# A change to a kernel

A Trainium2 kernel in raw Bass. Each change is traced through the code before it is run; then its result is given, and at the end why.

## The inputs

From the reference program:

~~~python
kernel_name = 'mk_xattn_seq_d4_seqx_r8_592f67'
~~~

The reference program's inputs, by name, type and shape:

~~~text
x: float32 [32, 64, 256]
ctx_2048: float32 [32, 64, 256]
mask_BxS2_ik0: int32 [32, 64]
mask_BxS2_bf1: bool [32, 64]
L0_xattn_ln1_scale: float32 [256]
L0_xattn_ln1_offset: float32 [256]
L0_xattn_wq1: float32 [256, 2048]
L0_xattn_bq1: float32 [2048]
L0_xattn_wk1: float32 [256, 2048]
L0_xattn_bk1: float32 [2048]
L0_xattn_wv1: float32 [256, 2048]
L0_xattn_bv1: float32 [2048]
L0_xattn_wo1: float32 [2048, 256]
L0_xattn_bo1: float32 [256]
L0_xattn_bias_k1: float32 [1, 1, 16, 128]
L0_xattn_bias_v1: float32 [1, 1, 16, 128]
L0_xattn_ln2_scale: float32 [256]
L0_xattn_ln2_offset: float32 [256]
L0_xattn_wq2: float32 [256, 2048]
L0_xattn_bq2: float32 [2048]
L0_xattn_wk2: float32 [256, 2048]
L0_xattn_bk2: float32 [2048]
L0_xattn_wv2: float32 [256, 2048]
L0_xattn_bv2: float32 [2048]
L0_xattn_wo2: float32 [2048, 256]
L0_xattn_bo2: float32 [256]
L0_xattn_bias_k2: float32 [1, 1, 16, 128]
L0_xattn_bias_v2: float32 [1, 1, 16, 128]
L0_xattn_ln_mlp_scale: float32 [256]
L0_xattn_ln_mlp_offset: float32 [256]
L0_xattn_w_fc1: float32 [256, 1024]
L0_xattn_b_fc1: float32 [1024]
L0_xattn_w_fc2: float32 [1024, 256]
L0_xattn_b_fc2: float32 [256]
L1_xattn_q_w: float32 [256, 256]
L1_xattn_q_b: float32 [256]
L1_xattn_kv_w: float32 [256, 512]
L1_xattn_kv_b: float32 [512]
L1_xattn_out_w: float32 [256, 256]
L1_xattn_out_b: float32 [256]
L1_xattn_postnorm_w: float32 [256]
L1_xattn_mlp_w1: float32 [256, 1024]
L1_xattn_mlp_b1: float32 [1024]
L1_xattn_mlp_w2: float32 [1024, 256]
L1_xattn_mlp_b2: float32 [256]
L2_xattn_ln1_w: float32 [256]
L2_xattn_ln1_b: float32 [256]
L2_xattn_q_w: float32 [256, 256]
L2_xattn_q_b: float32 [256]
L2_xattn_k_w: float32 [256, 256]
L2_xattn_k_b: float32 [256]
L2_xattn_v_w: float32 [256, 256]
L2_xattn_v_b: float32 [256]
L2_xattn_cproj_w: float32 [256, 256]
L2_xattn_cproj_b: float32 [256]
L2_xattn_ln2_w: float32 [256]
L2_xattn_ln2_b: float32 [256]
L2_xattn_fc_w: float32 [256, 1024]
L2_xattn_fc_b: float32 [1024]
L2_xattn_proj_w: float32 [1024, 256]
L2_xattn_proj_b: float32 [256]
L3_xattn_Wg: float32 [32, 64]
L3_xattn_bg: float32 [32]
L3_xattn_Wtheta: float32 [32, 64]
L3_xattn_btheta: float32 [32]
L3_xattn_Wphi: float32 [32, 64]
L3_xattn_bphi: float32 [32]
L3_xattn_Wz: float32 [64, 32]
L3_xattn_bz: float32 [64]
L3_xattn_gamma: float32 [64]
L3_xattn_beta: float32 [64]
~~~

## The kernel

This version passes the check below. Parts that the changes do not touch are left out, as marked.

~~~python
import math
from contextlib import ExitStack
import numpy as np
import concourse.bass as bass
from concourse import mybir
from concourse.alu_op_type import AluOpType as ALU
F32 = mybir.dt.float32
F32R = mybir.dt.float32r
I32 = mybir.dt.int32
U8 = mybir.dt.uint8
BF16 = mybir.dt.bfloat16
ACT = mybir.ActivationFunctionType
AX = mybir.AxisListType
P = 128
NB, SEQ, D = 32, 64, 256
TOK = NB * SEQ
TILES = TOK // P
KT = D // P
FF = 4 * D
FT = FF // P
CH = 512
NCH = TOK // CH
# ... lines 23 to 27 left out
NHP = H0 // 2
UPP = 2 * NCH
# ... lines 30 to 61 left out
def build(nc, wpack, ctxT, ctx_tok, x_in, mask1, mask2, cols_in, rows_in, vb_in, out, spill):
    ctx = ExitStack()
    with ctx:
        def sb(name, cols, dt=F32):
            return ctx.enter_context(nc.sbuf_tensor(name, [P, cols], dt))
        def semaphore(name):
            return ctx.enter_context(nc.semaphore(name))
# ... lines 69 to 77 left out
        def cut(t, k):
            return t.rearrange("p (k n) -> p k n", k=k)
# ... lines 80 to 91 left out
        split_arena = sb("split_arena", 4096, F32R)
# ... lines 93 to 96 left out
        ps = ctx.enter_context(nc.psum_tensor("ps", [P, 8, 512], F32))
# ... lines 98 to 104 left out
        def col(name, j=0, n=1):
            a = COLS[name][0] + j
            return cols[:, a:a + n]
        def row(name):
            return rows[:, ROWS.index(name), :]
        ident = col("ident", 0, P)
        s_cols, s_rows, s_ctx, s_raw, s_vb, s_mask, s_spill, s_back, s_out = (
            semaphore("s_" + s) for s in "cols rows ctx raw vb mask spill back out".split())
# ... lines 113 to 116 left out
        def split3(e, dst, lhs, rhs, start, stop):
            for n, (a, b) in enumerate(((0, 0), (0, 1), (1, 0))):
                last = e.matmul(dst, lhs[a], rhs[b], start=start and n == 0, stop=stop and n == 2,
                                skip_group_check=True)
# ... lines 121 to 155 left out
        def piece_act(e, n, nth, k):
            a = slice(k * PACK // F_PIECES, (k + 1) * PACK // F_PIECES)
            e.wait_ge(s_raw, n * 16 + 16)
            e.activation(W[n % 2][0][:, a], raw[:, a], ACT.Copy).then_inc(f_hi.sem, 1)
        def piece_dve(e, n, nth, k):
            a = slice(k * PACK // F_PIECES, (k + 1) * PACK // F_PIECES)
            e.wait_ge(f_hi.sem, f_hi.at(nth * F_PIECES + k))
            e.tensor_tensor(W[n % 2][1][:, a], raw[:, a], W[n % 2][0][:, a].bitcast(F32), ALU.subtract).then_inc(f_lo.sem, 1)
            if k == F_PIECES - 1:
                e.wait_ge(f_lo.sem, piece(nth, k))
                e.wait_ge(w_lo.sem, w_lo.at(n - 1))
                e.sem_inc(w_lo.sem, 1)
        def piece(nth, k):
            return f_lo.at((nth - 4) * F_PIECES + k)
        def split_dve(e, n, b, nth, pair=False):
# ... lines 171 to 200 left out
        def context_act(e):
            e.wait_ge(s_ctx, 16)
            for k in range(KT):
                e.activation(cT[0][:, k, :], ctxraw[:, k, :], ACT.Copy).then_inc(c_hi.sem, 1)
# ... lines 205 to 220 left out
        class Parts:
            def __init__(self, pe, act, dve, pool):
                self.pe, self.act, self.dve, self.pool = pe, act, dve, pool
        class Norm:
# ... lines 225 to 234 left out
            def split(self, e, c, l=0):
                e.wait_ge(self.s["lo"].sem, self.s["lo"].at(l * (NCH * KT) + c * KT + (KT - 1)))
            def dve(self, e, c, l=0):
                self.dve_stats(e, c, l)
                self.dve_x(e, c, l)
# ... lines 240 to 283 left out
            def dve_lo(self, e, c, l=0):
                for k in range(KT):
                    e.wait_ge(self.s["hi"].sem, self.s["hi"].at((l * NCH + c) * KT + k))
                    e.tensor_tensor(hT[1][:, k, bass.ds(c * CH, CH)], tn[:, k, :],
                                                      hT[0][:, k, bass.ds(c * CH, CH)].bitcast(F32), ALU.subtract).then_inc(self.s["lo"].sem, 1)
            def pool(self, e, c, row=None, l=0):
                self.pool_pow(e, c, l)
                self.pool_row(e, c, row, l)
            def pool_pow(self, e, c, l=0):
                g = l * NCH + c
                if self.kind != "none":
                    e.wait_ge(self.s["var"].sem, self.s["var"].at(g))
                    e.tensor_tensor(r0, vare, minus_half, ALU.pow).then_inc(self.s["pow"].sem, 1)
            def pool_row(self, e, c, row, l=0):
                g = l * NCH + c
                if row is not None:
                    e.wait_ge(self.s["x"].sem, self.s["x"].at(g))
                    settled(e)
                    xs = x_sb[:, bass.ds(c * TPC, TPC), :]
                    e.tensor_tensor(xs, xs, each(row, TPC), ALU.add).then_inc(self.x_plus.sem, 1)
            def pe(self, e, c, banks, l=0):
                g = l * NCH + c
                e.wait_ge(self.s["x"].sem, self.s["x"].at(g))
                e.wait_ge(self.s["ev"].sem, self.s["ev"].at(g * KT - 1))
                for k in range(KT):
                    for j in range(TPC):
                        ins = e.transpose(ps[:, banks[k], j * P:(j + 1) * P], xn[:, j, k * P:(k + 1) * P], ident)
                    ins.then_inc(self.s["T"].sem, 1)
# ... lines 312 to 316 left out
            def act(self, e, c, banks, l=0):
                for part in range(2 * KT):
                    self.act_part(e, c, banks, part, l)
            def act_part(self, e, c, banks, part, l=0):
# ... lines 321 to 327 left out
                else:
                    e.wait_ge(s["ev"].sem, s["ev"].at(g * KT + k))
                    e.activation(hT[0][:, k, bass.ds(c * CH, CH)], tn[:, k, :], ACT.Copy).then_inc(s["hi"].sem, 1)
# ... lines 331 to 342 left out
        BQ, BK, BV, BS, BT, BO, BW = 0, 1, 2, (3, 4), 5, 6, 7
# ... lines 344 to 348 left out
        class Step:
# ... lines 350 to 356 left out
            def pack(self, w):
                n = self.l * NHP + w
                return w_lo.at(n if self.i is None else self.i * 2 + n)
        def pe_step(e, z):
            t = z.t
            if z.live(0):
# ... lines 363 to 365 left out
                e.wait_ge(A["kb"].sem, z.at(A["kb"], 0))
# ... lines 367 to 372 left out
            if z.i is None and t in NORM_STEP:
                e.wait_ge(A["pt"].sem, z.at(A["pt"], -2))
                norm0.pe(e, NORM_STEP[t], NB0_HEAD, z.l)
            if z.live(1):
                u = t + 1
                w, c, hd = u // UPP, u % UPP // 2, u % 2
                if u % UPP == 0:
                    e.wait_ge(w_lo.sem, z.pack(w))
# ... lines 381 to 392 left out
            if z.live(-1):
                b = (t - 1) % 2
                e.wait_ge(A["nrm"].sem, z.at(A["nrm"], -1))
                e.wait_ge(A["pt"].sem, z.at(A["pt"], -2))
# ... lines 397 to 413 left out
            if z.live(-1):
                u = t - 1
                e.wait_ge(A["pt"].sem, z.at(A["pt"], -1))
# ... lines 417 to 438 left out
        def act_step(e, z):
# ... lines 440 to 447 left out
            if z.live(1):
                u = t + 1
                b = u % 2
                if u % UPP == 0:
                    e.wait_ge(w_lo.sem, z.pack(u // UPP))
# ... lines 453 to 456 left out
                e.activation(ks[b][:, :, 0:SEQ], cut(ps[:, BK, :], BPC), ACT.Identity, bias=head_col(u, 1)).then_inc(A["ke"].sem, 1)
            if z.live(-1):
# ... lines 459 to 463 left out
                e.activation(pts[u % 2][SEQ:P, :, SEQ:P], src[:, :, SEQ:P], ACT.Copy).then_inc(A["pt"].sem, 1)
# ... lines 465 to 470 left out
        def dve_step(e, z):
            t = z.t
            if z.live(1):
                u = t + 1
                if u % UPP == 0:
                    e.wait_ge(w_lo.sem, z.pack(u // UPP))
                e.wait_ge(A["S"].sem, z.at(A["S"], -1))
                e.tensor_copy(ks[u % 2][:, :, SEQ:KEYS0], each(head_col(u, 2), BPC)).then_inc(A["kb"].sem, 1)
# ... lines 479 to 486 left out
            if z.live(-4):
# ... lines 488 to 493 left out
                e.tensor_tensor(xs, cut(ps[:, BW, :], 2), xs, ALU.add).then_inc(A["acc"].sem, 1)
# ... lines 495 to 514 left out
        def run_units(e, step, l, head, tail):
            lead, turn, drain = 5, 2 * UPP, 4
# ... lines 517 to 523 left out
            for t in range(lead + trips * turn, UNITS + drain):
# ... lines 525 to 561 left out
        def nothing(e, t=None):
# ... lines 563 to 585 left out
        def out_row(l):
            return rows[:, bass.ds(l, 1), :].rearrange("p a d -> p (a d)")
        def pool_attend(e):
# ... lines 589 to 593 left out
            e.tensor_tensor(xs, xs, each(row("bo1"), TPC), ALU.add).then_inc(norm0.x_plus.sem, 1)
# ... lines 595 to 610 left out
            return run
        M = dict(zip("W1 W2".split(), stages("pe", 2, "m_W1 m_W2")))
        M |= zip("gel gh".split(), stages("act", 2, "m_gel m_gh"))
# ... lines 614 to 622 stand in the diff
            pack = (2 * NHP, 2 * NHP + 3, 2 * NHP + 6)[which]
            w1 = [w.rearrange("p (q k n) -> p q k n", k=KT, n=D) for w in W[pack % 2]]
            w2 = [cut(w, FT) for w in W[(pack + 1) % 2]]
            base = x_sb if residual is None else residual
# ... lines 627 to 641 left out
            def dve(e, c, first, last):
                if first and which == 0:
                    split_dve(e, pack + 1, (pack + 1) % 2, 3)
                for f in range(FT):
                    g = c * FT + f
# ... lines 647 to 652 stand in the diff
                        {"stats": n.dve_stats, "x": n.dve_x, "lo": n.dve_lo}[part](e, m, turn)
                    if last and seam is not None and f in (2, 4, 6):
                        piece_dve(e, seam, nth, f // 2 - 1)
                e.wait_ge(s["W2"].sem, s["W2"].at(c * FT + (FT - 1)))
                e.wait_ge(xr.sem, xr.at(c + x0))
                rt = base[:, bass.ds(c * TPC, TPC), :]
                e.tensor_tensor(x_sb[:, bass.ds(c * TPC, TPC), :],
                                              ps[:, 2:4, :].rearrange("p b (t d) -> p (b t) d", d=D), rt, ALU.add).then_inc(s["res"].sem, 1)
                if last and seam is not None:
                    piece_dve(e, seam, nth, F_PIECES - 1)
            @by_chunks
            def act(e, c, first, last):
                if first and which == 0:
                    split_act(e, pack + 1, (pack + 1) % 2, 3, False)
                for f in range(FT):
                    g = c * FT + f
                    e.wait_ge(s["W1"].sem, s["W1"].at(g))
                    e.wait_ge(s["gl"].sem, s["gl"].at(g - 2))
# ... lines 671 to 677 stand in the diff
                        e.wait_ge(s["W1"].sem, s["W1"].at((NCH - 1) * FT + f))
                        piece_act(e, seam, nth, f // 2)
            @by_chunks
            def pool(e, c, first, last):
# ... lines 682 to 695 stand in the diff
                    ins = split3(e, ps[:, f % 2, :], [w[:, f // 2, k, f % 2 * P:(f % 2 + 1) * P] for w in w1],
                                 [x[:, k, bass.ds(c * CH, CH)] for x in hT], k == 0, k == KT - 1)
                ins.then_inc(s["W1"].sem, 1)
            def start(e):
                norm.split(e, 0, l)
                e.wait_ge(w_lo.sem, w_lo.at(pack))
                up(e, 0, 0)
                up(e, 0, 1)
            @by_chunks
# ... lines 705 to 710 stand in the diff
                    elif not last:
                        norm.split(e, c + 1, l)
                        up(e, c + 1, 0)
                    if first and which == 0 and f == 0:
                        e.wait_ge(w_lo.sem, w_lo.at(pack + 1))
                    if first and which and f % 2 == 0:
                        e.wait_ge(f_lo.sem, piece(2 * which + 3, f // 2))
                    e.wait_ge(s["gl"].sem, s["gl"].at(c * FT + f))
                    if f == 0:
                        e.wait_ge(s["res"].sem, s["res"].at(c - 1))
                    for j in range(TPC):
                        ins = split3(e, ps[:, 2 + j // 2, j % 2 * D:(j % 2 + 1) * D],
# ... lines 723 to 728 stand in the diff
                        e.wait_ge(s["W1"].sem, s["W1"].at(NCH * FT - 1))
                        e.sem_inc(w_used.sem, 1)
                if last:
                    e.wait_ge(s["W2"].sem, s["W2"].at(NCH * FT - 1))
                    e.sem_inc(w_used.sem, 1)
            return s, start, Parts(pe, act, dve, pool)
        G = H1 // 2
# ... lines 736 to 741 stand in the diff
                self.at, self.number, self.emptied, self.ahead, self.bank = {}, {}, {}, {}, {}
                self.total = {self.ON_ACT: 0, self.ON_DVE: 0}
                self.newest = {}
# ... lines 745 to 754 stand in the diff
                        if use[0] != "norm":
                            self.number[use] = len(self.number) + 1
# ... lines 757 to 763 stand in the diff
            NU = NB // UB
            UH = HT // SEQ // UB
            NS = KT * UB
            NH = NB * SEQ // HT
            pack = 2 * NHP + 2 + 3 * (layer - 1)
# ... lines 769 to 777 stand in the diff
                arena, [2 * KT * 4 * P, G * P, 2 * G * P, 2 * 2 * 4 * D, NB // 4 * SEQ // 2, KT * HT, 2 * KT * 4 * nk] + [UB * KT * SEQ] * 2)
            raw_mask = t[:, 0:NB // 4 * SEQ].bitcast(I32) if own else arena[:, ARENA - P:].bitcast(U8)
            kv = [cut(a, KT) for a in carve(split_arena[:, 8 * D:], [KT * 4 * P] * 2)]
            qz = [cut(a, 8) for a in carve(qz, [KT * 4 * P] * 2)]
# ... lines 782 to 786 left out
            pt = cut(pt, G)
            maskb = maskb.bitcast(BF16)
            pick = carve(small[:, 72:72 + 2 * PW], [PW] * 2)
            sel32, sel, spare = small[:, 168:172], small[:, 172:174].bitcast(BF16), small[:, 174:175]
# ... lines 791 to 793 left out
            asp = [[cut(split_arena[:, (2 * r + i) * D:(2 * r + i + 1) * D], KT) for i in range(2)] for r in range(2)]
            slots = Slots()
            slots.put(-1, ("q", 0), ("kc", 0), *([("kh", 0)] if own else []))
            slots.put(0, ("v", 0, 0), ("row",), *([("v", 0, 1)] if own else [("q", 1)]))
            for u in range(NU + 2):
# ... lines 799 to 801 left out
                if own:
# ... lines 803 to 808 left out
                    if more and r in (2, 3):
                        slots.put(u, ("v", nh, r - 2))
                    if u in (2, 3):
                        slots.put(u, ("norm", norm, NCH - 1, u - 2))
# ... lines 813 to 828 stand in the diff
            def out_of(use):
                if use[0] == "norm":
                    return use[1].s["ev"].sem, use[1].s["ev"].at(use[2] * KT + use[3])
                return (A_out if use[0] in slots.ON_ACT else V_out), slots.emptied[use]
            def bank_of(use):
                return ps[:, slots.bank[use], :]
            def weights(e, k):
                e.wait_ge(f_lo.sem, piece(nth_pack - 1, k))
# ... lines 837 to 843 stand in the diff
                    use[1].pe_half(e, use[2], slots.bank[use], use[3])
                    return
                h = use[1] if use[0] != "row" else None
                if use[0] in ("q", "kc", "kh"):
# ... lines 848 to 857 left out
                elif use[0] == "v":
                    if h == 0:
                        weights(e, 2)
                    if own:
                        e.wait_ge(kv_done, h + 1)
                    for m in range(2):
                        r = use[2] * 2 + m
                        i = h * nv + r
                        for k in range(KT):
                            if own:
                                lhs = [x[:, k, r * P:(r + 1) * P] for x in kv]
                            else:
                                lhs = [x[:, k, i * P:(i + 1) * P] for x in cT]
# ... lines 871 to 878 left out
                else:
                    e.wait_ge(lo_done, 2 * h + 2 if own else h + 1)
# ... lines 881 to 883 left out
                ins.then_inc(J_in, 1)
            def pe_scores(e, u):
                h, r = u // UH, u % UH
                if r == 0:
                    e.wait_ge(q_mask, h + 1)
                    e.wait_ge(*out_of(("kh" if own else "kc", h)))
                if u == 0:
                    e.wait_ge(mask_ready, layer)
                    e.wait_ge(before.sem, before.at(NCH - 1))
# ... lines 893 to 908 left out
                ins.then_inc(S_done, 1)
            def pe_transpose(e, u):
                e.wait_ge(exp_done, u + 1)
# ... lines 912 to 963 stand in the diff
                if use[0] == "norm":
                    b = (slots.bank[use],) * KT
                    use[1].act_part(e, use[2], b, use[3])
# ... lines 967 to 969 left out
                h, bank = use[1], bank_of(use)
                e.wait_ge(J_in, number[use])
                if use[0] == "q":
                    if h:
                        e.wait_ge(q_mask, h)
                    for m in range(KT):
                        ins = e.activation(qp[:, m, :], bank[:, m * HT:(m + 1) * HT], ACT.Identity, bias=col(qb, m))
                elif use[0] == "v":
                    i = use[2]
                    if h >= 2:
                        e.wait_ge(P_done, (h - 1) * UH)
# ... lines 981 to 987 left out
                else:
                    if h >= 2:
                        e.wait_ge(S_done, (h - 1) * UH)
# ... lines 991 to 994 left out
                ins.then_inc(A_out, 1)
            def load_mask(e):
                for j in range(G // KT):
                    e.dma_start(raw_mask[PW * j:PW * j + 4, :], mask.rearrange("(i b) s -> i (b s)", i=4)).then_inc(s_mask, 16)
            def act(e):
                for use in uses_of[-1]:
                    act_use(e, use)
                e.activation(spare, col("one"), ACT.Exp)
                if own:
                    e.wait_ge(before.sem, before.at(NCH - 1))
                    e.dma_start(spill.rearrange("(t p) d -> p t d", p=P), x_sb).then_inc(s_spill, 16)
                for u in range(NU + 1):
                    if 1 <= u <= NU:
                        e.wait_ge(T_done, u)
                        if u > 1:
                            e.wait_ge(P_done, u - 1)
                        e.activation(pt, ps[:, BT[0]:BT[0] + 2, :].rearrange("p b (g n) -> p (b g) n", n=P), ACT.Copy).then_inc(p_copied, 1)
                    for use in uses_of[u][:1]:
                        act_use(e, use)
# ... lines 1014 to 1035 stand in the diff
                bank = bank_of(use)
                e.wait_ge(J_in, number[use])
                if use[0] == "row":
                    ins = e.tensor_tensor(brow, bank[:, 0:D], row(out_row), ALU.add)
                else:
                    p = use[1]
                    if p % 4 == 0:
                        e.wait_ge(x_bias, 1 + p // 4)
                    ins = e.tensor_tensor(x_sb[:, p, :], bank[:, 0:D], x_sb[:, p, :], ALU.add)
                ins.then_inc(V_out, 1)
            def dve_lo(e, w):
                p, part = (w // 2, slice(w % 2 * SEQ, (w % 2 + 1) * SEQ)) if own else (w, slice(0, P))
                e.wait_ge(hi_done, w + 1)
                e.tensor_tensor(asp[p % 2][1][:, :, part], cut(o[:, 0:KT * UB * SEQ], KT),
                                asp[p % 2][0][:, :, part].bitcast(F32), ALU.subtract).then_inc(lo_done, 1)
            def dve(e):
# ... lines 1052 to 1056 left out
                e.tensor_copy(bvs[0], col(vb, 0, KT)).then_inc(b_split, 1)
                e.wait_ge(b_split, 1)
                e.tensor_tensor(bvs[1], col(vb, 0, KT), bvs[0].bitcast(F32), ALU.subtract).then_inc(b_split, 1)
                e.wait_ge(sel_done, 1)
                e.tensor_copy(sel, sel32)
# ... lines 1062 to 1068 stand in the diff
                        cells = ps[:, 0:G // KT, 0:KT * P].rearrange("p j (g n) -> p j g n", n=nk)
                        e.wait_ge(S_done, u + 1)
                        if u:
                            e.wait_ge(sub_done, u)
                        e.tensor_reduce(mx[u % 2], cells, axis=AX.X, op=ALU.max).then_inc(max_done, 1)
                        e.wait_ge(max_done, u + 1)
                        if u >= 2:
                            e.wait_ge(T_done, u - 1)
# ... lines 1077 to 1087 stand in the diff
                        e.wait_ge(inv_done, w + 1)
                        if w:
                            e.wait_ge(lo_done, w)
                        e.tensor_tensor(o[:, 0:UB * KT * SEQ].rearrange("p (k b n) -> p b k n", b=UB, k=KT),
# ... lines 1092 to 1097 stand in the diff
                        norm.dve_x(e, NCH - 1)
                    if u == 4:
                        norm.dve_lo(e, NCH - 1)
                    step, first = (8, 9) if own else (4, 5)
                    for c in range(NCH - 1):
                        at = first + step * c
                        if u == at:
                            e.wait_ge(*out_of(("out", 4 * c + 3)))
# ... lines 1106 to 1116 stand in the diff
                ins.then_inc(v_zero, 1)
                for h in range(NH):
                    if own:
                        if h:
                            e.wait_ge(*out_of(("v", h - 1, 1)))
# ... lines 1122 to 1128 left out
                        ins.then_inc(kv_done, 1)
                    e.wait_ge(*out_of(("q", h)))
                    if h == 0:
                        e.wait_ge(before.sem, before.at(NCH - 1))
                    if h >= 2:
                        e.wait_ge(S_done, (h - 1) * UH)
# ... lines 1135 to 1137 left out
                    ins.then_inc(q_mask, 1)
                    if h == 0:
                        norm.pool_pow(e, NCH - 1)
                        e.wait_ge(*out_of(("row",)))
                        if own:
                            e.wait_ge(s_spill, 16)
                    if h % 2 == 0:
                        c = h // 2
                        e.wait_ge(norm.s["x"].sem, norm.s["x"].at(c))
                        xs = x_sb[:, c * TPC:(c + 1) * TPC, :]
                        e.tensor_tensor(xs, xs, each(brow, TPC), ALU.add).then_inc(x_bias, 1)
# ... lines 1149 to 1165 stand in the diff
        (z_c,) = (s.phase(16) for s in stages("", 0, "z_c"))
        (z_o,) = (s.phase(NCH) for s in stages("", 0, "z_o"))
        (z_p,) = (s.phase(1) for s in stages("", 0, "z_p"))
        (z_w,) = (s.phase(NCH // 2) for s in stages("", 0, "z_w"))
        s_ct = [semaphore(f"s_ct{b}") for b in range(2)]
# ... lines 1171 to 1183 left out
        def sp_context(e):
            e.wait_ge(mlp2["res"].sem, mlp2["res"].at(0))
# ... lines 1186 to 1190 left out
        def pe_tiles(e):
            e.wait_ge(mlp2["res"].sem, mlp2["res"].at(NCH - 1))
            for t in range(-1, TILES + 3):
# ... lines 1194 to 1213 left out
                if 0 <= u < TILES:
                    e.wait_ge(yT_ok, u + 1)
                    wait(e, wy_ok, u)
                    e.matmul(ps[:, 7, 0:D], col("wz", 0, P)[0:2 * CI, :], yT[u % 2][0:2 * CI, :], start=True, stop=True).then_inc(wy_done, 1)
# ... lines 1218 to 1230 left out
                if 0 <= u < TILES:
                    e.wait_ge(fT_ok, u + 1)
                    wait(e, yT_ok, u)
                    for jh in range(2):
                        for a in range(2):
                            ins = e.matmul(ps[a * CI:(a + 1) * CI, 6, 0:D], gx[u % 4][:, jh, a * CI:(a + 1) * CI],
                                           fT[:, (2 * a + jh) * D:(2 * a + jh + 1) * D], start=jh == 0, stop=jh == 1,
                                           skip_group_check=True)
                    ins.then_inc(Y_done, 1)
        def act_tiles(e):
            for t in range(TILES + 2):
                u = t - 2
                if u >= 0:
                    e.wait_ge(zT_done, u + 1)
                    wait(e, Y_done, u)
                    e.activation(cut(fT, 2), ps[:, 4:6, :], ACT.Copy).then_inc(fT_ok, 1)
# ... lines 1247 to 1255 left out
                if u >= 0:
                    e.wait_ge(Y_done, u + 1)
                    wait(e, wy_done, u - 1)
                    e.activation(yT[u % 2][0:2 * CI, :], ps[0:2 * CI, 6, 0:D], ACT.Copy).then_inc(yT_ok, 1)
# ... lines 1260 to 1269 left out
        def dve_tiles(e):
            for t in range(-1, TILES + 3):
# ... lines 1272 to 1280 left out
                if u < TILES:
# ... lines 1282 to 1285 left out
                    e.tensor_scalar(ph[b][lower, :], ps[upper, 0, 0:D], col("bph")[lower, :], None, ALU.add).then_inc(tp_ok, 1)
                    wait(e, Y_done, u - 3)
                    e.tensor_tensor(gx[u % 4], cut(ps[:, 1, 0:4 * CI], 2), each(row("bg")[:, 0:2 * CI], 2), ALU.add).then_inc(gx_ok, 1)
                u = t - 3
                if u >= 0:
                    e.wait_ge(wy_done, u + 1)
                    e.tensor_scalar(wy[:, u, :], ps[:, 7, 0:D], col("bz"), None, ALU.add).then_inc(wy_ok, 1)
# ... lines 1293 to 1300 left out
            count = [0]
            def then(ins):
                ins.then_inc(z_c.sem, 1)
                e.wait_ge(z_c.sem, z_c.at(count[0]))
                count[0] += 1
            e.wait_ge(z_st, TILES)
# ... lines 1307 to 1321 left out
            for c in range(NCH):
                w, x = wy[:, c * TPC:(c + 1) * TPC, :], x_sb[:, c * TPC:(c + 1) * TPC, :]
                if c % 2 == 0:
                    then(e.tensor_scalar(w, w, zs[8], zs[10], ALU.subtract, ALU.mult))
                    e.scalar_tensor_tensor(x, w, col("bet"), x, ALU.add, ALU.add).then_inc(z_o.sem, 1)
# ... lines 1327 to 1355 left out
        def act_program(e):
            begin(e, "act")
            act_attend(e)
# ... lines 1359 to 1365 stand in the diff
            mlp2_part.act(e)
            act_tiles(e)
        def dve_program(e):
# ... lines 1369 to 1375 left out
            dve_tiles(e)
        def pool_program(e):
            begin(e, "pool")
# ... lines 1379 to 1385 stand in the diff
            pool_tiles(e)
        block = ctx.enter_context(nc.Block())
        block.sync(sp_program)
# ... lines 1389 to 1392 left out
def kernel(**inputs):
# ... lines 1394 to 1420 left out
    vb = np.stack([np.concatenate(p) for p in pairs])
    consts = np.zeros((P, NCOL), np.float32)
    def put(name, *vectors):
        blocks = [a.reshape(-1, P).T if a.ndim == 1 else a for a in vectors]
        block = np.concatenate(blocks, axis=1)
        consts[:block.shape[0], COLS[name][0]:COLS[name][0] + block.shape[1]] = block
    one, nil = np.ones(D, np.float32), np.zeros(D, np.float32)
# ... lines 1428 to 1443 left out
    for name, w in (("bth", "btheta"), ("bph", "bphi"), ("bz", "bz"), ("gam", "gamma"), ("bet", "beta")):
        put(name, np.tile(v[f3 + w], 2)[:, None])
# ... lines 1446 to 1471 left out
    spill = nc.dram_tensor("spill", (TOK, D), F32, kind="Internal").ap()
# ... lines 1473 to 1475 left out
~~~

## The check

Each version is built for the chip and then run in the instruction-level simulator with its race detector on. The run must end, and the outputs must be finite and agree with the reference within bounds. A version can fail by a data race, a semaphore race, a deadlock, NaN or inf, wrong values, a read of memory that it has not written, or a refusal by the build. The simulator fills memory that was never written with NaN and refuses most reads of bytes that still belong to an earlier tile.

## Change 1, to the kernel above

~~~diff
--- before.py
+++ after.py
@@ -614,9 +614,9 @@
         M |= zip("gl res".split(), stages("dve", 2, "m_gl m_res"))
         gelu, resid = arena[:, 0:2 * CH], cut(arena[:, 2 * CH:2 * CH + TILES * D], TILES)
         gelu = cut(gelu, 2)
-        gsp = [[split_arena[:, (2 * b + i) * CH:(2 * b + i + 1) * CH] for i in range(2)] for b in range(2)]
+        gsp = [[split_arena[:, a * CH:(a + 1) * CH] for a in b] for b in ((0, 2), (3, 1))]
         (r_plus,) = stages("pool", 2, "r_plus")
-        def mlp(which, func, norm, nxt, out_row, residual, seam):
+        def mlp(which, func, norm, nxt, out_row, residual, seam, front=None):
             s = {k: v.phase(NCH * (1 if k == "res" else FT)) for k, v in M.items()}
             xr, x0 = (r_plus.phase(NCH), 0) if residual is not None else (norm.x_plus, 2 * NCH if which == 0 else 0)
             l = 2 if which == 0 else 0
@@ -647,6 +647,8 @@
                     e.wait_ge(s["gh"].sem, s["gh"].at(g))
                     e.wait_ge(s["W2"].sem, s["W2"].at(g - 2))
                     e.tensor_tensor(gsp[f % 2][1], gelu[:, f % 2, :], gsp[f % 2][0].bitcast(F32), ALU.subtract).then_inc(s["gl"].sem, 1)
+                    if first and f == 0 and front is not None:
+                        front.last.dve(e)
                     for n, part, m, turn in norm_work("dve", f, c, first):
                         if part == "stats" and not first:
                             e.wait_ge(s["res"].sem, s["res"].at(m))
@@ -671,7 +673,11 @@
                     e.activation(gelu[:, f % 2, :], ps[:, f % 2, :], func, bias=col(f"fb{which}", f)).then_inc(s["gel"].sem, 1)
                     e.wait_ge(s["gel"].sem, s["gel"].at(g))
                     e.wait_ge(s["W2"].sem, s["W2"].at(g - 2))
+                    if first and f == 0 and front is not None:
+                        e.wait_ge(*front.asp_read)
                     e.activation(gsp[f % 2][0], gelu[:, f % 2, :], ACT.Copy).then_inc(s["gh"].sem, 1)
+                    if first and f == 0 and front is not None:
+                        front.last.act(e)
                     for n, part, m, turn in norm_work("act", f, c, first):
                         n.act_part(e, m, banks, part, turn)
                     if last and seam is not None and f % 2:
@@ -682,14 +688,16 @@
                 if first and which == 0:
                     for j in range(1, NCH):
                         norm.pool(e, j, row(out_row), l)
+                if first and which:
+                    norm.pool(e, NCH - 1, norm.row)
                 if residual is not None:
+                    if first:
+                        e.wait_ge(s_back, 16)
                     rt = base[:, bass.ds(c * TPC, TPC), :]
                     settled(e)
                     e.tensor_tensor(rt, rt, each(row(out_row), TPC), ALU.add).then_inc(xr.sem, 1)
-                if not (first and which == 0):
-                    n, m = (norm, NCH - 1) if first else (nxt, c - 1)
-                    if n is not None:
-                        n.pool(e, m, n.row)
+                if not first and nxt is not None:
+                    nxt.pool(e, c - 1, nxt.row)
             def up(e, c, f):
                 e.wait_ge(s["gel"].sem, s["gel"].at(c * FT + (f - 2)))
                 for k in range(KT):
@@ -705,6 +713,8 @@
             def pe(e, c, first, last):
                 for f in range(FT):
                     if first and f == 0:
+                        up(e, 0, 2)
+                    elif first and f == 1:
                         pass
                     elif f + 1 < FT:
                         up(e, c, f + 1)
@@ -723,6 +733,8 @@
                                      [g[:, j * P:(j + 1) * P] for g in gsp[f % 2]],
                                      [w[:, f, :] for w in w2], f == 0 and j % 2 == 0, f == FT - 1)
                     ins.then_inc(s["W2"].sem, 1)
+                    if first and f == 0 and front is not None:
+                        front.last.pe(e)
                     for n, _, m, turn in norm_work("pe", f, c, first):
                         n.pe(e, m, banks, turn)
                     if last and f == FT - 2:
@@ -736,6 +748,8 @@
         PW = 2 * DH1
         HT = CH // 2
         mask_ready = semaphore("mask_ready")
+        class Next:
+            lead = after_act = last = asp_read = None
         class Slots:
             ON_ACT, ON_DVE = ("q", "kc", "kh", "v"), ("out", "row")
             def __init__(self):
@@ -745,10 +759,10 @@
             def put(self, u, *uses):
                 for use in uses:
                     self.at.setdefault(u, []).append(use)
-            def count(self, first, last):
+            def count(self, first, pair, last):
                 for u in range(-1, last):
                     for i, use in enumerate(self.at.get(u, ())):
-                        self.bank[use] = first[i] if u < 0 else (7, 5)[i % 2]
+                        self.bank[use] = first[i] if u < 0 else pair(i, use)
                         self.ahead[use] = self.newest.get(self.bank[use])
                         self.newest[self.bank[use]] = use
                         self.newest[u, self.bank[use]] = use
@@ -757,7 +771,7 @@
                             who = self.ON_ACT if use[0] in self.ON_ACT else self.ON_DVE
                             self.total[who] += 1
                             self.emptied[use] = self.total[who]
-        def narrow(layer, norm, nxt, qb, kb, vb, out_row, mask, before, drain):
+        def narrow(layer, norm, nxt, qb, kb, vb, out_row, mask, before, then):
             own = layer == 1
             nk = 2 * SEQ if own else SEQ
             UB = 1 if own else 2
@@ -769,9 +783,9 @@
             wb = W[pack % 2]
             nth_pack, nth_pool = next(FAST), next(POOLED)
             scale = 1.0 / (DH1 if own else math.sqrt(DH1))
-            BT, BP = (4, 5), 6
-            S_done, T_done, P_done, P_half, J_in, A_out, q_mask, V_out, kv_done = (
-                semaphore(f"h{layer}_{n}") for n in "scores probsT values half filled act_out qmask dve_out keysvalues".split())
+            BT, BP, BJ = (4, 5), (6,) if own else (5, 6), (7, 5) if own else (7, 4)
+            S_done, T_done, P_done, J_in, A_out, q_mask, V_out, kv_done = (
+                semaphore(f"h{layer}_{n}") for n in "scores probsT values filled act_out qmask dve_out keysvalues".split())
             max_done, sub_done, exp_done, p_copied, inv_done, mul_done, hi_done, lo_done, x_bias, sel_done, b_split, v_zero = (
                 semaphore(f"h{layer}_{n}") for n in "max sub exp copied inv mul hi lo xbias sel bsplit vzero".split())
             qz, pt, t, v, maskb, qp, kT, o, inv = carve(
@@ -813,16 +827,19 @@
                     if u >= 14 and u % 8 in (6, 7):
                         slots.put(u, ("norm", nxt, (u - 14) // 8, u % 8 - 6))
                 else:
-                    if u >= 2:
-                        slots.put(u, ("out", u - 2))
                     if more and u:
                         slots.put(u, *([("q", nh)] if r == 0 else []), *([("kc", nh)] if r == 0 or nh == 1 else []),
                                   *([("v", nh, 0)] if r == 1 else []))
-                    if u in (2, 3):
-                        slots.put(u, ("norm", norm, NCH - 1, u - 2))
-                    if u >= 7 and u % 4 == 3 and (u - 7) // 4 < NCH - 1:
-                        slots.put(u, *(("norm", nxt, (u - 7) // 4, k) for k in range(KT)))
-            slots.count((7, 5, 4), NU + 2)
+                    n, c = (norm, NCH - 1) if u < 7 else (nxt, (u - 7) // 4)
+                    early = u == 3 or (u >= 7 and u % 4 == 3 and c < NCH - 1)
+                    if early:
+                        slots.put(u, ("norm", n, c, 0))
+                    if u >= 2:
+                        slots.put(u, ("out", u - 2))
+                    if early:
+                        slots.put(u, ("norm", n, c, 1))
+            slots.count((7, 5, 4) if own else (7, 4),
+                        lambda i, use: BJ[i % 2] if own or not use[0] in ("q", "kc", "v", "out", "norm") else BJ[use[0] in ("kc", "norm")], NU + 2)
             number = slots.number
             n_uses = len(number)
             uses_of = {u: slots.at.get(u, ()) for u in range(-1, NU + 2)}
@@ -837,7 +854,7 @@
             def pe_use(e, u, use):
                 if slots.ahead[use] is not None:
                     e.wait_ge(*out_of(slots.ahead[use]))
-                if slots.bank[use] == BT[1] and 1 <= u <= NU:
+                if slots.bank[use] == BJ[1] and 1 <= u <= NU:
                     e.wait_ge(p_copied, u)
                 bank = bank_of(use)
                 if use[0] == "norm":
@@ -912,52 +929,54 @@
                 if u:
                     e.wait_ge(p_copied, u)
                 for half in range(2):
-                    use = slots.newest.get((u if u else 0, BT[half])) or (slots.newest.get((-1, BT[half])) if u == 0 else None)
+                    use = slots.newest.get((u, BT[half])) or (slots.newest.get((-1, BT[half])) if u == 0 else None)
                     if use is not None:
                         e.wait_ge(*out_of(use))
+                    if BT[half] == BP[0] and u:
+                        e.wait_ge(mul_done, u)
                     for n in range(4):
                         ins = e.transpose(ps[:, BT[half], n * P:(n + 1) * P], t[u % 2][:, 4 * half + n, :], ident)
                 ins.then_inc(T_done, 1)
-            def pe_values(e, u, b):
+            def pe_values(e, u):
                 h, r = u // UH, u % UH
-                if b == 0:
-                    e.wait_ge(p_copied, u + 1)
-                    if u:
-                        e.wait_ge(mul_done, u)
-                    e.wait_ge(*out_of(("v", h, r // 2 if own else 0)))
-                else:
-                    e.wait_ge(P_half, u + 1)
+                e.wait_ge(p_copied, u + 1)
+                if u:
+                    e.wait_ge(mul_done, u)
+                e.wait_ge(*out_of(("v", h, r // 2 if own else 0)))
                 for what in range(2):
                     for k in range(KT):
                         for half in range(2):
-                            for j in range(G // KT):
-                                rows_b = slice(b * nk, (b + 1) * nk)
-                                at = (b * 2 + what) * KT * SEQ + k * SEQ
-                                lhs = (v[h % 2][half][rows_b, r, k * P + j * PW:k * P + (j + 1) * PW] if what == 0
-                                       else pick[half][rows_b, :])
-                                ins = e.matmul(ps[j * PW:(j + 1) * PW, BP, at:at + SEQ], lhs,
-                                               pt[rows_b, j * KT + k, half * SEQ:(half + 1) * SEQ],
-                                               start=half == 0, stop=half == 1, skip_group_check=True)
-                ins.then_inc(P_done if b == UB - 1 else P_half, 1)
+                            for b in range(UB):
+                                for j in range(G // KT):
+                                    rows_b = slice(b * nk, (b + 1) * nk)
+                                    at = what * KT * SEQ + k * SEQ
+                                    lhs = (v[h % 2][half][rows_b, r, k * P + j * PW:k * P + (j + 1) * PW] if what == 0
+                                           else pick[half][rows_b, :])
+                                    ins = e.matmul(ps[j * PW:(j + 1) * PW, BP[b], at:at + SEQ], lhs,
+                                                   pt[rows_b, j * KT + k, half * SEQ:(half + 1) * SEQ],
+                                                   start=half == 0, stop=half == 1, skip_group_check=True)
+                ins.then_inc(P_done, 1)
             def pe(e):
                 e.wait_ge(norm.s["ev"].sem, norm.s["ev"].at((NCH - 1) * KT - 1))
                 for use in uses_of[-1]:
                     pe_use(e, -1, use)
-                for u in range(NU + 2):
+                for u in range(NU + 1):
                     if u < NU:
                         pe_scores(e, u)
                     if 1 <= u <= NU:
                         pe_transpose(e, u - 1)
                     if u == NU:
                         e.wait_ge(sub_done, NU)
-                        drain(e)
-                    behind = list(range(UB)) if 1 <= u <= NU else []
+                        then.lead(e)
                     for i, use in enumerate(uses_of[u]):
-                        if i and behind:
-                            pe_values(e, u - 1, behind.pop(0))
+                        if i == 1 and u:
+                            pe_values(e, u - 1)
                         pe_use(e, u, use)
-                    for b in behind:
-                        pe_values(e, u - 1, b)
+                    if len(uses_of[u]) < 2 and u:
+                        pe_values(e, u - 1)
+            def pe_last(e):
+                for use in uses_of[NU + 1]:
+                    pe_use(e, NU + 1, use)
                 e.wait_ge(J_in, n_uses)
                 e.sem_inc(w_used.sem, 1)
             def act_use(e, use):
@@ -1014,22 +1033,29 @@
                     if u < NU:
                         e.wait_ge(sub_done, u + 1)
                         e.activation(t[u % 2], t[u % 2], ACT.Exp, scale=scale).then_inc(exp_done, 1)
-                    for use in uses_of[u][1:UB]:
+                        if u == NU - 1:
+                            e.activation(spare, col("one"), ACT.Gelu_apprx_tanh)
+                    for use in uses_of[u][1:] if not own else ():
                         act_use(e, use)
-                    if 1 <= u <= NU:
-                        w = u - 1
-                        p, part = (w // 2, slice(w % 2 * SEQ, (w % 2 + 1) * SEQ)) if own else (w, slice(0, P))
-                        e.wait_ge(mul_done, w + 1)
-                        if p >= 2 and part.start == 0:
-                            e.wait_ge(J_in, number["out", p - 2])
-                        e.activation(asp[p % 2][0][:, :, part], cut(o[:, 0:KT * UB * SEQ], KT), ACT.Copy).then_inc(hi_done, 1)
-                    for use in uses_of[u][UB:]:
+                    if 1 <= u < NU:
+                        act_hi(e, u - 1)
+                    for use in uses_of[u][1:] if own else ():
                         act_use(e, use)
-                    if NU - 2 <= u:
+                    if NU - 2 <= u < NU:
                         e.wait_ge(J_in, number["v", NH - 1, nv // 2 - 1])
                         piece_act(e, pack + 2, nth_pack, u - (NU - 2))
+            def act_hi(e, w):
+                p, part = (w // 2, slice(w % 2 * SEQ, (w % 2 + 1) * SEQ)) if own else (w, slice(0, P))
+                e.wait_ge(mul_done, w + 1)
+                if p >= 2 and part.start == 0:
+                    e.wait_ge(J_in, number["out", p - 2])
+                e.activation(asp[p % 2][0][:, :, part], cut(o[:, 0:KT * UB * SEQ], KT), ACT.Copy).then_inc(hi_done, 1)
+            def act_last(e):
+                act_hi(e, NU - 1)
+                piece_act(e, pack + 2, nth_pack, 2)
                 e.wait_ge(J_in, n_uses)
                 piece_act(e, pack + 2, nth_pack, F_PIECES - 1)
+                then.after_act(e)
             def dve_use(e, use):
                 if use[0] not in slots.ON_DVE:
                     return
@@ -1062,7 +1088,7 @@
                 e.wait_ge(s_mask, 16 * 4 * layer)
                 e.tensor_scalar(maskb, raw_mask, 0.0, NEG, ALU.is_equal, ALU.mult).then_inc(mask_ready, 1)
                 e.wait_ge(mask_ready, layer)
-                for u in range(NU + 2):
+                for u in range(NU + 1):
                     if u >= 2:
                         dve_lo(e, u - 2)
                     if u < NU:
@@ -1077,11 +1103,11 @@
                         m4 = mx[u % 2].rearrange("p j (g a) -> p j g a", a=1).to_broadcast([P, G // KT, NS, nk])
                         e.tensor_tensor(t[u % 2].rearrange("p (j k) (b n) -> p j (k b) n", k=KT, n=nk), cells, m4,
                                         ALU.subtract).then_inc(sub_done, 1)
-                    for use in uses_of[u]:
+                    for use in uses_of[u] if own else ():
                         dve_use(e, use)
                     if 1 <= u <= NU:
                         w = u - 1
-                        both = ps[:, BP, 0:UB * 2 * KT * SEQ].rearrange("p (b s k n) -> p b s k n", b=UB, s=2, k=KT)
+                        both = ps[:, BP[0]:BP[0] + UB, 0:2 * KT * SEQ].rearrange("p b (s k n) -> p b s k n", s=2, k=KT)
                         e.wait_ge(P_done, w + 1)
                         e.reciprocal(inv[:, 0:UB * KT * SEQ].rearrange("p (b k n) -> p b (k n)", b=UB, k=KT),
                                      both[:, :, 1, :, :].rearrange("p b k n -> p b (k n)")).then_inc(inv_done, 1)
@@ -1092,6 +1118,8 @@
                                         both[:, :, 0, :, :],
                                         inv[:, 0:UB * KT * SEQ].rearrange("p (b k n) -> p b k n", b=UB, k=KT),
                                         ALU.mult).then_inc(mul_done, 1)
+                    for use in uses_of[u] if not own else ():
+                        dve_use(e, use)
                     if u == 0:
                         norm.dve_stats(e, NCH - 1)
                     if u == 1:
@@ -1106,11 +1134,18 @@
                             nxt.dve_stats(e, c)
                         if u == at + 1:
                             nxt.dve_x(e, c)
-                        if u == at + (7 if own else 3):
+                        if u == at + (7 if own else 3) and u < NU:
                             nxt.dve_lo(e, c)
-                    if NU - 1 <= u:
-                        piece_dve(e, pack + 2, nth_pack, u - (NU - 1))
-                piece_dve(e, pack + 2, nth_pack, 3)
+                    if u == NU - 1:
+                        piece_dve(e, pack + 2, nth_pack, 0)
+            def dve_last(e):
+                dve_lo(e, NU - 1)
+                nxt.dve_lo(e, NCH - 2)
+                piece_dve(e, pack + 2, nth_pack, 1)
+                for use in uses_of[NU + 1]:
+                    dve_use(e, use)
+                for k in (2, 3):
+                    piece_dve(e, pack + 2, nth_pack, k)
             def pool(e):
                 for a in v[0] + v[1]:
                     ins = e.memset(a.rearrange("p m n -> p (m n)"), 0.0)
@@ -1149,17 +1184,27 @@
                     if h == 1:
                         split_pool(e, pack + 1, (pack + 1) % 2, nth_pool, False)
                     if h >= 3 and h % 2 == 1:
-                        nxt.pool(e, (h - 3) // 2, nxt.row)
+                        nxt.pool_pow(e, (h - 3) // 2)
+                    if h >= 4 and h % 2 == 0:
+                        nxt.pool_row(e, h // 2 - 2, nxt.row)
+                nxt.pool_row(e, NCH - 2, nxt.row)
+            then.asp_read = J_in, number["out", TILES - 2]
+            then.last = Parts(pe_last, act_last, dve_last, None)
             return load_mask, Parts(pe, act, dve, pool)
+        next1, next2 = Next(), Next()
         norm1 = Norm("none", 0.0, static_affine("one"))
         mlp0, mlp0_start, mlp0_part = mlp(0, ACT.Gelu, norm0, norm1, "b_fc2", None, 2 * NHP + 2)
         rms1 = Norm("rms", 1e-6, static_affine("rms"))
-        load_mask1, narrow1_part = narrow(1, norm1, rms1, "l1q", "l1k", "l1v", "out_b", mask1, mlp0["res"], lambda e: mlp1_start(e))
+        load_mask1, narrow1_part = narrow(1, norm1, rms1, "l1q", "l1k", "l1v", "out_b", mask1, mlp0["res"], next1)
         norm2 = Norm("layer", 1e-5, static_affine("l2n"))
-        mlp1, mlp1_start, mlp1_part = mlp(1, ACT.Gelu_apprx_tanh, rms1, norm2, "mlp_b2", resid, 2 * NHP + 5)
+        mlp1, mlp1_start, mlp1_part = mlp(1, ACT.Gelu_apprx_tanh, rms1, norm2, "mlp_b2", resid, 2 * NHP + 5, next1)
         norm2m = Norm("layer", 1e-5, static_affine("l2m"), row=row("proj_b"))
-        load_mask2, narrow2_part = narrow(2, norm2, norm2m, "l2q", "l2k", "l2v", "cproj_b", mask2, mlp1["res"], lambda e: mlp2_start(e))
-        mlp2, mlp2_start, mlp2_part = mlp(2, ACT.Gelu_apprx_tanh, norm2m, None, None, None, None)
+        load_mask2, narrow2_part = narrow(2, norm2, norm2m, "l2q", "l2k", "l2v", "cproj_b", mask2, mlp1["res"], next2)
+        mlp2, mlp2_start, mlp2_part = mlp(2, ACT.Gelu_apprx_tanh, norm2m, None, None, None, None, next2)
+        def fetch_residual(e):
+            e.dma_start(resid, spill.rearrange("(t p) d -> p t d", p=P)).then_inc(s_back, 16)
+        next1.lead, next1.after_act = mlp1_start, fetch_residual
+        next2.lead, next2.after_act = mlp2_start, nothing
         F_done, pj_done, zT_done, Y_done, wy_done, z_exp, fT_ok, yT_ok, z_max, z_neg, tp_ok, z_rec, gx_ok, wy_ok, z_st, z_nrm = (
             semaphore(f"z_{n}") for n in
             "F proj probsT Y wy exp fT yT max neg thetaphi rec gx wbias stats norm".split())
@@ -1359,7 +1404,6 @@
             mlp0_part.act(e)
             load_mask1(e)
             narrow1_part.act(e)
-            e.dma_start(resid, spill.rearrange("(t p) d -> p t d", p=P)).then_inc(s_back, 16)
             mlp1_part.act(e)
             load_mask2(e)
             narrow2_part.act(e)
@@ -1379,7 +1423,6 @@
             pool_attend(e)
             mlp0_part.pool(e)
             narrow1_part.pool(e)
-            e.wait_ge(s_back, 16)
             mlp1_part.pool(e)
             narrow2_part.pool(e)
             mlp2_part.pool(e)
~~~

### Trace

1. Hunks in order.
- `gsp` is remapped inside `split_arena`; `mlp` gains `front`.
- DVE, ACT and PE in `mlp` call `front.last` at the first f=0; ACT first waits on `front.asp_read`.
- Pool in `mlp` runs `norm.pool` before the residual add and waits `s_back` there.
- PE issues `up(e, 0, 2)` at f=0 and nothing at f=1.
- `Next` is added, and `count` takes a bank function.
- In layer 2, BT=(4,5), BP=(5,6), BJ=(7,4); `P_half` goes. Layer 1 keeps its banks.
- Layer-2 slots are reordered, and transposes into BP[0] wait `mul_done`.
- `pe_values` does both b at once; the loops lose their last trip to `pe_last`, `act_last` and `dve_last`.
- Pool splits `nxt.pool` into pow and row.
- The residual DMA moves into `fetch_residual`.

2. Does `gsp` hit a live `asp`? In units of 512 columns, gsp[0]=(0:512, 1024:1536) and gsp[1]=(1536:2048, 512:1024). asp[0] is 0:512, asp[1] is 512:1024, and `kv` starts at 2048. TILES=16, so out 14 reads asp[0] and out 15 reads asp[1]. At f=0 ACT writes 0:512 after `e.wait_ge(*front.asp_read)`, which is out 14's J_in. DVE writes 1024:1536, which `asp` never touches. At f=1 DVE writes 512:1024 after `gh` of f=1, and ACT gives that only after `act_last` waited `J_in, n_uses`. Both overlaps are ordered.

3. Do the three moved tails wait in a circle? ACT: gh(0), then `act_hi(NU-1)`, piece 2, `J_in` n_uses, piece 3. DVE: gh(0), gl(0), `dve_lo(NU-1)`, `nxt.dve_lo(2)`, piece 1, out 15, pieces 2 and 3. PE: up 2 after gel(0), piece 0, gl(0), W2 of f=0, out 15. The chain is gh(0) → gl(0) → W2(0) → out 15 → J_in → last piece. hi comes from ACT before its J_in wait, and lo from DVE before its out wait. Piece 0 at PE's f=0 comes from DVE at u=NU-1, with ACT's half at u=NU-2. PE needs piece 1 only at f=2. There is no cycle.

4. Does out 14 arrive before `asp_read` blocks? Layer 2, NU=16: out 14 is at u=16, inside `range(NU + 1)`. It needs lo of tile 14, from DVE step 16, with hi from ACT step 15. Layer 1's out placement is left out, but DVE waits out 4c+3 at u=9, 17, 25, which fits out p at 2p+3: out 14 at 31 and out 15 at 33=NU+1. The order is consistent.

5. Is each W1 product issued once? `start` issues f=0 and 1, f=0 issues 2, f=1 passes, f=2 issues 3. `up(0,2)` waits gel(0), so bank 0 is read before it is overwritten. Banks 0 to 3 held scores; `lead` follows `sub_done, NU`, after DVE's last read of them. The early gelu takes arena 0:512, inside qz, whose last score reads PE completed before W1(0).

6. Layer-2 banks. Slot -1: q→7, kc→4. Slot 0: v→7, row→4, q→7. Slot 2: q→7, kc→4, out→7. Slot 3: v→7, norm→4, out→7, norm→4. Slot 15: norm, out 13, norm. Does bank 4 stay ordered? `pe_use` tests `BJ[1]`, which is 4, and waits p_copied u; transposes(u) wait `newest` of (u,4). For u=0 that is row, whose PE write waited on kc. In bank 5, transposes(u) wait `mul_done, u`, so the product of tile u-1 has been read; values(u) wait p_copied u+1. Bank 6 waits mul_done inside `pe_values`. ACT, DVE and PE thus never meet unordered there.

7. Accumulation in `pe_values`: for each (what, k), half 0 starts and half 1 adds. b picks bank 5 or 6 and j picks a 32-partition quadrant. Could one start clear another open group? The Trainium skill's PSUM page says a start clears one bank on the quadrants written; each bank and quadrant has one open group at a time. Its ban on different row tiles in one bank is also met, as b=0 and b=1 have separate banks. The DVE view `p b (s k n)` covers columns 0:256 of both banks, all written.

8. Is values issued exactly once for each tile? At u=1, [kc, v] puts it at i==1; at u=16 the single out leaves it to `len(uses_of[u]) < 2`; u=0 gives none. Is slot 3 live? ACT does v, exp, norm0, norm1; PE does v, values, norm0, out 1, norm1. norm1 waits ev of norm0, which ACT reaches after exp 3, which needs only DVE's sub at step 3. out 1 needs lo 2, from hi at ACT step 2. It moves. At slot 2 out 0 needs q2 emptied, and ACT does that first.

9. Pool in layer 2: pow of c=0,1,2 at h=3,5,7, with stats at DVE steps 5, 9, 13; rows at h=4, h=6 and after the loop, with x at steps 6, 10, 14. h=4 follows S_done 6 and sets q_mask 5 before its row wait, so scores 8 are not held. x_bias 3 and 4 precede outs 8 and 12. For rms1 the row is None, so `pool_row` returns. `nxt` chunk 2's lo falls at u=32 or u=16, equal to NU, and `dve_last` takes it over.

10. `fetch_residual` fills arena 1024:5120, over qz, pt and t (G=8 from the two-bank copy). ACT issues it after `J_in, n_uses`, so every transpose and value matmul is complete; `o` lies above. Pool's `s_back` wait precedes the first residual add. The spill's completion reaches ACT through Pool's s_spill wait, x_bias, V_out and J_in.

11. Does the mlp's norm statistic read out 15's rows too early? On DVE, `front.last.dve` precedes `norm_work`. The last piece waits f_lo of an instruction after out 15's add, so that write is ordered. `norm_work`, its banks and the body of `dve_stats` are left out.

12. New names: `lead` and `after_act` are set on the instances before the programs run, and `asp_read` and `last` inside `narrow`. The added Gelu on `spare` rewrites a one-column scratch on ACT alone; no printed line reads it. w_used keeps its order on PE.

13. No fault was found. The riskiest new access is ACT's write of gsp[0][0] over asp[0], closed by `e.wait_ge(*front.asp_read)`; next is bank 5 shared by transposes and values, closed by `e.wait_ge(mul_done, u)`. Residual risk lies in the unseen norm and attention lines. The forecast is a pass.

Verdict before the run: it passes the check (chance of passing: 82 in 100).

### Result

The version passed the check. It also gave the right result on a Trainium2 chip.

## Why change 1 passed

A near version deadlocked:

~~~text
DeadlockException: Deadlock detected!
simulate(): machine quiescent with 52 timeline(s) still parked — deadlock:
  core 0 I-14941: parked on SemWait { wait: SyncWait { sync_type: semaphore, id: 164, ant_name: Some("m_gl"), wait_mode: sem_ge_imm, wait_value: Some(72), wait_reg: None }, receive_overhead_ns: 29 }
  core 0 I-14959: p
~~~

From that version to this one:

~~~diff
--- before.py
+++ after.py
@@ -1141,6 +1141,5 @@
             def dve_last(e):
                 dve_lo(e, NU - 1)
-                if own:
-                    nxt.dve_lo(e, NCH - 2)
+                nxt.dve_lo(e, NCH - 2)
                 piece_dve(e, pack + 2, nth_pack, 1)
                 for use in uses_of[NU + 1]:
~~~

The easiest place to break is the third chunk's low half of `nxt`. In `narrow`, `at = first + step * c` gives 25 in layer 1 and 13 in layer 2 for c = 2. `nxt.dve_lo(e, c)` is then due at u = 25 + 7 = 32 and u = 13 + 3 = 16, which is NU in both layers. The new guard `and u < NU` therefore skips it in both, and only `nxt.dve_lo(e, NCH - 2)` in `dve_last` supplies it.

The near version put that line under `if own:`, so layer 2 never subtracted chunk 2 and `lo` stayed KT = 2 increments short. Its message names `m_gl` at 72. Each `mlp` takes NCH * FT = 32 counts on top of the 2 that `stages("dve", 2, "m_gl m_res")` puts ahead, so 67 to 98 belong to the third `mlp`, and 72 is its g = 5, inside its first chunk. That fits the differing line, which acts in layer 2 alone.

The likely chain is that ACT's copy into `tn` for chunk 3 waits for the missing `lo` in lines left out, DVE then waits for the next `gh`, and `gl` stops. The message does not name that pair. The rule is from the code: every increment removed from the loop that a kept wait still counts must be made once elsewhere, here in the tail, for each layer.

The trace in hindsight. The forecast was right. The end of step 9 decided it: "`nxt` chunk 2's lo falls at u=32 or u=16, equal to NU, and `dve_last` takes it over." Step 3 also placed that call in the DVE chain. No step that the forecast rests on is false. Step 1 is wrong on one detail: ACT's loop does not lose a trip, as its `range(NU + 1)` is unchanged and only the guards inside it are narrowed. Step 4 inferred layer 1's out slots from DVE's waits, step 11 left the body of `norm_work` open, and step 13 kept a doubt over unseen norm lines. The simulator run settles those for the checker, and the chip gave the right result in the run reported. The trace ranked the `asp` overlap as riskiest, while the near version broke at the moved `lo`, which the trace had closed.

To carry over. When the last trips of a software-pipelined loop move into a tail shared by two layers, compute for each layer which guarded calls fall on the removed trips or are cut by a new guard on a kept trip, and check that the tail makes each of them once.
